# A change to a kernel

A Trainium2 kernel in Tile for eight cores. Each change is traced through the code before it is run; then its result is given, and at the end why.

## The inputs

From the reference program:

~~~python
kernel_name = 'mk_macaron_d1_jaxref_r8_d9d753'
~~~

The reference program's inputs, by name, type and shape, before any split over the cores:

~~~text
L0_attn_x: bfloat16 [32, 256, 128]
L0_attn_Wq: bfloat16 [128, 128]
L0_attn_Wk: bfloat16 [128, 128]
L0_attn_Wv: bfloat16 [128, 128]
L0_attn_Wo: bfloat16 [128, 128]
L0_attn_bo: bfloat16 [128]
L0_ffn_ln1_g: bfloat16 [128]
L0_ffn_ln1_b: bfloat16 [128]
L0_ffn_Wqkv: bfloat16 [128, 384]
L0_ffn_Wproj: bfloat16 [128, 128]
L0_ffn_ln2_g: bfloat16 [128]
L0_ffn_ln2_b: bfloat16 [128]
L0_ffn_Wgate: bfloat16 [128, 8]
L0_ffn_W1: bfloat16 [8, 128, 512]
L0_ffn_b1: bfloat16 [8, 512]
L0_ffn_W2: bfloat16 [8, 512, 128]
L0_ffn_b2: bfloat16 [8, 128]
~~~

## The kernel

This version passes the check below.

~~~python
import math
import ml_dtypes
import numpy as np
import concourse.bass as bass
from concourse import mybir
from concourse.kernels.custom_comms.mesh import tile_mesh_allgather_device
dt = mybir.dt
AF = mybir.ActivationFunctionType
ALU = mybir.AluOpType
AX = mybir.AxisListType
F32, F16, BF16 = dt.float32, dt.float16, dt.bfloat16
GROUP = [list(range(8))]
EPS = 1e-5
CAPACITY = 2048.0
def input_shard_spec():
    return {"L0_attn_x": (("core_a", "core_b", "hbm"), None, None)}
def _f32_consts():
    p = np.arange(128)
    f = (p % 64) // 8 % 4
    inv = (1.0 / 10000.0 ** (np.arange(0, 8, 2, dtype=np.float32) / np.float32(8.0))).astype(np.float32)
    ang = np.arange(256, dtype=np.float32)[None, :] * inv[f][:, None]
    cos, sin = np.cos(ang), np.sin(ang)
    sc = np.float32(1.0 / math.sqrt(8.0))
    expw = np.tile(8.0 - np.arange(8, dtype=np.float32), (128, 1))
    return np.concatenate([cos * sc, sin * sc, cos, sin, expw], axis=1).astype(np.float32)
def _bf16_consts():
    p = np.arange(128)
    ident = np.eye(128)
    tri = (p[:, None] <= p[None, :]).astype(np.float64)
    ones = np.ones((128, 128))
    return np.concatenate([ident, tri, ones], axis=1).astype(ml_dtypes.bfloat16)
BIG = 60000.0
def _f16_consts():
    sel = np.zeros((128, 4, 2, 64))
    for hp in range(2):
        sel[48 + hp, :, hp, :] = 1.0
    r = np.arange(64)
    sel[64:, :, :] = BIG * np.eye(64)[:, None, None, :]
    tq = np.zeros((128, 64))
    tk = np.zeros((128, 64))
    tq[64:] = -BIG * (r[None, :] < r[:, None])
    tk[64:] = -BIG * (r[None, :] > r[:, None])
    return np.concatenate([sel.reshape(128, 512), tq, tk], axis=1).astype(np.float16)
def kernel(tc, ins, outs):
    nc = tc.nc
    V, S, G, T = nc.vector, nc.scalar, nc.gpsimd, nc.tensor
    out = outs[0]
    PS = bass.MemoryType.PSUM
    cf_d = nc.inline_tensor(_f32_consts(), name="cf32")
    cb_d = nc.inline_tensor(_bf16_consts(), name="cbf16")
    rk_d = nc.inline_tensor(
        np.repeat((np.arange(8)[None, :] < np.arange(8)[:, None]).astype(np.float32), 8, axis=1), name="rkmask"
    )
    ch_d = nc.inline_tensor(_f16_consts(), name="cf16")
    with (
        tc.manual_schedule(engines={mybir.EngineType.PE, mybir.EngineType.Activation, mybir.EngineType.DVE}),
        tc.tile_pool(name="const", bufs=1) as cp,
        tc.tile_pool(name="state", bufs=1) as sp,
        tc.tile_pool(name="work", bufs=2) as wp,
        tc.tile_pool(name="small", bufs=3) as mp,
        tc.tile_pool(name="psm", bufs=2, space=PS) as psm,
        tc.tile_pool(name="pst", bufs=3, space=PS) as pst,
        tc.tile_pool(name="psx", bufs=2, space=PS) as psx,
        tc.tile_pool(name="pso", bufs=1, space=PS) as pso,
    ):
        cb = cp.tile([128, 128 * 3], BF16, name="cb")
        nc.scalar.dma_start(out=cb[:], in_=cb_d[:, :])
        xin = [cp.tile([128, 4, 128], BF16, name=f"xin{j}") for j in range(2)]
        xd = ins["L0_attn_x"][:, :, :].rearrange("b (q p) d -> p (b q) d", p=128)
        nc.sync.dma_start(out=xin[0][:], in_=xd[:, 0:4, :])
        rows = cp.tile([36, 128], BF16, name="rows")
        for i, k in enumerate(["L0_ffn_ln1_g", "L0_ffn_ln1_b", "L0_ffn_ln2_g", "L0_ffn_ln2_b"]):
            nc.sync.dma_start(out=rows[32 + i : 33 + i, :], in_=ins[k][:].rearrange("(o d) -> o d", o=1))
        nc.sync.dma_start(out=rows[0:32, :], in_=ins["L0_ffn_b1"][:, :].rearrange("e (c f) -> (e c) f", f=128))
        wqkv = cp.tile([128, 384], BF16, name="wqkv")
        nc.scalar.dma_start(out=wqkv[:], in_=ins["L0_ffn_Wqkv"][:, :])
        ch = cp.tile([128, 640], F16, name="ch")
        nc.scalar.dma_start(out=ch[:], in_=ch_d[:, :])
        cf = cp.tile([128, 1024 + 8], F32, name="cf")
        nc.scalar.dma_start(out=cf[:], in_=cf_d[:, :])
        nc.sync.dma_start(out=xin[1][:], in_=xd[:, 4:8, :])
        wproj = cp.tile([128, 128], BF16, name="wproj")
        nc.sync.dma_start(out=wproj[:], in_=ins["L0_ffn_Wproj"][:, :])
        wg = cp.tile([128, 8], BF16, name="wg")
        nc.sync.dma_start(out=wg[:], in_=ins["L0_ffn_Wgate"][:, :])
        bo = cp.tile([1, 128], BF16, name="bo")
        wa = cp.tile([128, 4, 128], BF16, name="wa")
        b2 = cp.tile([32, 4, 128], BF16, name="b2")
        rkm = cp.tile([128, 64], F32, name="rkm")
        w1 = cp.tile([128, 8, 512], BF16, name="w1")
        w2 = cp.tile([128, 8, 4, 128], BF16, name="w2")
        def load_rest():
            for e in range(0, 8, 2):
                nc.sync.dma_start(
                    out=w1[:, e : e + 2, :], in_=ins["L0_ffn_W1"][e : e + 2, :, :].rearrange("e d f -> d e f")
                )
                nc.sync.dma_start(
                    out=w2[:, e : e + 2, :, :],
                    in_=ins["L0_ffn_W2"][e : e + 2, :, :].rearrange("e (c f) d -> f e c d", f=128),
                )
                yield
            G.memset(b2[:], 0.0)
            for t in range(4):
                nc.sync.dma_start(out=b2[8 * t : 8 * t + 8, t, :], in_=ins["L0_ffn_b2"][:, :])
            yield
            pid = nc.sync.partition_id()
            nc.sync.dma_start(out=rkm[:], in_=rk_d[bass.ds(pid, 1), :].to_broadcast([128, 64]))
            yield
            for i, k in enumerate(["L0_attn_Wq", "L0_attn_Wk", "L0_attn_Wv", "L0_attn_Wo"]):
                nc.sync.dma_start(out=wa[:, i, :], in_=ins[k][:, :])
            nc.sync.dma_start(out=bo[:], in_=ins["L0_attn_bo"][:].rearrange("(o d) -> o d", o=1))
            yield
            for j in range(2):
                for hp in range(2):
                    G.tensor_copy(
                        perm(wap[:, j, :])[:, hp, :, :],
                        wa[:, j, :].rearrange("p (c h i) -> p h i c", h=2, i=8)[:, hp, :, :],
                    )
        tabs = (cf[:, 0:512], cf[:, 512:1024])
        expw = cf[:, 1024:1032]
        idb = cb[:, 0:128]
        trib = cb[:, 128:256]
        oneb = cb[:, 256:384]
        qd = [cp.tile([128, 2, 8, 256], F16, name=f"qd{j}") for j in range(3)]
        kz = [cp.tile([128, 8, 4, 2, 64], F16, name=f"kz{j}") for j in range(3)]
        kd = [cp.tile([128, 2, 8, 256], F16, name=f"kd{j}") for j in range(3)]
        qz = [cp.tile([128, 8, 4, 2, 64], F16, name=f"qz{j}") for j in range(3)]
        zsel = ch[:, 0:512].rearrange("p (o c) -> p o c", o=1).to_broadcast([128, 8, 512])
        def clear_copy(d):
            G.memset(d[:, 1, :, :].rearrange("p a t -> p (a t)").bitcast(F32), 0.0)
        def set_mask(eng, d, c0):
            m = ch[:, c0 : c0 + 64].rearrange("p (o c) -> p o c", o=1).to_broadcast([128, 32, 64])
            eng(d[:, 0, :, :].rearrange("p a (b t) -> p (a b) t", t=64), m)
        def set_select(eng, d):
            eng(d[:].rearrange("p a b h t -> p (a b h t)").rearrange("p (u c) -> p u c", c=512), zsel)
        nhalf = cp.tile([128, 8], F32, name="nhalf")
        V.memset(nhalf[:], -0.5)
        euler = cp.tile([128, 32], F32, name="euler")
        V.memset(euler[:], math.e)
        for d in (kd[0], kd[1]):
            clear_copy(d)
        id16 = cp.tile([128, 128], F16, name="id16")
        V.tensor_copy(id16[:], idb)
        id32 = cp.tile([128, 128], F32, name="id32")
        V.tensor_copy(id32[:], idb)
        scr = [nc.dram_tensor(f"scr{i}", [2, 2, 3, 8, 8, 256], F16) for i in range(12)]
        mscr = [nc.dram_tensor(f"mscr{i}", [2, 8, 4, 64], F16) for i in range(12)]
        vz = [cp.tile([128, 2, 4, 8, 18], F16, name=f"vz{j}") for j in range(2)]
        prob = [cp.tile([128, 6 * 512], F16, name=f"prob{i}") for i in range(2)]
        cols = cp.tile([128, 36], F32, name="cols")
        b1c = cols[:, 0:32].rearrange("p (e c) -> p e c", e=8)
        g1c, be1c, g2c, be2c = (cols[:, 32 + i : 33 + i] for i in range(4))
        perm = lambda a: a.rearrange("p (h i c) -> p h i c", h=2, i=8)
        wqr = cp.tile([128, 4, 128], BF16, name="wqr")
        wvf = cp.tile([128, 128], BF16, name="wvf")
        wap = cp.tile([128, 2, 128], BF16, name="wap")
        wv5 = wqkv[:].rearrange("p (c h s i) -> p s h i c", h=2, s=3, i=8)
        def prepare():
            set_mask(V.tensor_copy, kd[0], 576)
            yield
            prow = psm.tile([128, 36], BF16, tag="m", name="prow")
            T.transpose(prow[:], rows[:], idb[0:36, 0:36])
            V.tensor_copy(cols[:], prow[:])
            yield
            for j in (1, 0):
                r = perm(wqr[:, 2 * j + 1, :])
                for hp in range(2):
                    V.tensor_copy(perm(wqr[:, 2 * j, :])[:, hp, :, :], wv5[:, j, hp, :, :])
                    V.tensor_scalar(
                        out=r[:, hp, 0:4, :], in0=wv5[:, j, hp, 4:8, :], scalar1=-1.0, scalar2=None, op0=ALU.mult
                    )
                    V.tensor_copy(r[:, hp, 4:8, :], wv5[:, j, hp, 0:4, :])
            yield
            set_select(V.tensor_copy, qz[0])
            yield
            V.tensor_copy(
                wvf[:].rearrange("p (h i) -> p h i", i=8),
                wqkv[:].rearrange("p (h s i) -> p h s i", s=3, i=8)[:, :, 2, :],
            )
            for j in range(2):
                G.memset(vz[j][:].rearrange("p a b c d -> p (a b c d)").bitcast(F32), 0.0)
                for hp in range(2):
                    G.memset(vz[j][64 * hp : 64 * hp + 64, :, :, :, 9 * hp + 8 : 9 * hp + 9], 1.0)
            prepared.add(("m", 0))
            yield
            set_mask(V.tensor_copy, kd[1], 576)
            yield
            set_select(V.tensor_copy, qz[1])
            prepared.add(("m", 1))
            clear_copy(qd[0])
            yield
            set_mask(V.tensor_copy, qd[0], 512)
            yield
            set_select(V.tensor_copy, kz[0])
            prepared.add(("s", 0))
            clear_copy(qd[1])
            yield
            set_mask(V.tensor_copy, qd[1], 512)
            set_select(S.copy, kz[1])
            prepared.add(("s", 1))
            clear_copy(kd[2])
            yield
            set_mask(G.tensor_copy, kd[2], 576)
            set_select(S.copy, qz[2])
            prepared.add(("m", 2))
            yield
            clear_copy(qd[2])
            set_mask(G.tensor_copy, qd[2], 512)
            set_select(S.copy, kz[2])
            prepared.add(("s", 2))
            for t_ in prob:
                G.memset(t_[:, 2048:3072].bitcast(F32), 0.0)
            yield
        prepared = set()
        x = [sp.tile([128, 4, 128], F32, name=f"x{j}") for j in range(2)]
        xn = [sp.tile([128, 4, 128], F32, name=f"xn{j}") for j in range(2)]
        h2 = [sp.tile([128, 512], F16, name=f"h2_{j}") for j in range(2)]
        h2lo = [sp.tile([128, 512], F16, name=f"h2lo_{j}") for j in range(2)]
        saved = sp.tile([128, 8, 4, 128], F16, name="saved")
        clock, pending, beside = [0], [], []
        def later(n, fn):
            pending.append((clock[0] + n, fn))
        def slot():
            clock[0] += 1
            due = [e_ for e_ in pending if e_[0] <= clock[0]]
            for e_ in due:
                pending.remove(e_)
            for e_ in due:
                e_[1]()
            for g_ in list(beside):
                if next(g_, beside) is beside:
                    beside.remove(g_)
        def run(main):
            for _ in main:
                slot()
        def drain():
            while pending or beside:
                slot()
        def chain(*gens):
            for g_ in gens:
                yield from g_
        order = mybir.DependencyInfo(mybir.DependencyClass.NoSync, mybir.DependencyReason.DATA)
        def act(kind, *args, **kw):
            S.activation(*args, **kw)
        def stats(src, double):
            st = mp.tile([128, 2, 6], F32, tag="bst", name="bst")
            mv = mp.tile([128, 2, 2], F32, tag="mv", name="mv")
            for t in range(2):
                V.bn_stats(st[:, t, :], src[:, t, :])
            for t in range(2):
                V.bn_aggr(mv[:, t, :], st[:, t, :])
            ve = mp.tile([128, 2, 2], F32, tag="ve", name="ve")
            V.tensor_scalar(out=ve[:, 0, :], in0=mv[:, :, 1], scalar1=EPS, scalar2=None, op0=ALU.add)
            if double:
                V.tensor_scalar(
                    out=ve[:, 1, :], in0=mv[:, :, 1], scalar1=1.0 + EPS, scalar2=EPS * EPS, op0=ALU.mult, op1=ALU.add
                )
            n = 2 if double else 1
            r = mp.tile([128, 2, 2], F32, tag="r", name="r")
            G.tensor_tensor(
                out=r[:, 0:n, :], in0=ve[:, 0:n, :], in1=nhalf[:, 0 : 2 * n].rearrange("p (a t) -> p a t", t=2), op=ALU.pow
            )
            return mv, r, ve[:, 1, :]
        def normalize(dst, src, mv, r):
            nm = mp.tile([128, 2], F32, tag="nmr", name="nmr")
            V.scalar_tensor_tensor(out=nm[:], in0=mv[:, :, 0], scalar=-1.0, in1=r, op0=ALU.mult, op1=ALU.mult)
            for t in range(2):
                S.activation(dst[:, t, :], src[:, t, :], AF.Identity, bias=nm[:, t : t + 1], scale=r[:, t : t + 1])
        def turned(src):
            p = psm.tile([128, 256], F32, tag="m", name="ptr")
            for t in range(2):
                T.transpose(p[:, 128 * t : 128 * t + 128], src[:, t, :], id32[:])
            return p
        def affine(p, gcol, bcol):
            d32 = wp.tile([128, 256], F32, tag="d32", name="d32")
            if gcol is not None:
                S.activation(d32[:], p[:], AF.Identity, bias=bcol, scale=gcol)
            else:
                S.copy(d32[:], p[:])
            return d32
        def split(hi, lo, d32):
            V.tensor_copy(hi, d32[:])
            G.tensor_tensor(out=lo, in0=d32[:], in1=hi, op=ALU.subtract)
        LOAD, TURN = 13, 8
        SC = 1.0 / math.sqrt(8.0)
        flat = lambda a: a.rearrange("p (o f) -> p o f", o=1)
        max_done, score_done = {-3, -2, -1}, {-3, -2, -1}
        def wait(n):
            for _ in range(n):
                yield
        def front(A, b, fast=False):
            ly, rope = A["ly"], A["rope"]
            idx = 4 * ly + b
            j, bb = divmod(b, 2)
            while not A["ready"][b]:
                yield
            src = A["src"][j][:, 2 * bb : 2 * bb + 2, :]
            mv, r, w_ = stats(src, rope)
            yield from wait(1 if fast else 3)
            if rope:
                xh = xn[j][:, 2 * bb : 2 * bb + 2, :]
                A["scale"][b] = mp.tile([128, 2], F32, tag=f"scale{b}", name="scale")
                V.tensor_tensor(out=A["scale"][b][:], in0=w_, in1=r[:, 1, :], op=ALU.mult)
                V.tensor_tensor(out=A["scale"][b][:], in0=A["scale"][b][:], in1=r[:, 0, :], op=ALU.mult)
            else:
                xh = wp.tile([128, 2, 128], F32, tag="xh", name="xh")
            normalize(xh, src, mv, r[:, 1 if rope else 0, :])
            yield from wait(1 if fast else 4)
            p = turned(xh)
            yield
            d32 = affine(p, g1c if rope else None, be1c)
            yield
            h16 = wp.tile([128, 256], F16, tag="h16", name="h16")
            hlo = wp.tile([128, 256], F16, tag="hlo", name="hlo")
            split(h16[:], hlo[:], d32)
            yield from wait(1 if fast else 3)
            hl = wp.tile([128, 2, 3, 256], F16, tag="hl", name="hl")
            sd = scr[idx]
            def store(w):
                (V if fast else G).tensor_copy(hl[:, w, 2 if w else 1, :], hl[:, w, 0, :])
                for hp in range(2):
                    nc.sync.dma_start(
                        out=sd[w, hp, :, :, :, :].rearrange("s i c t -> (i c) s t"), in_=hl[64 * hp : 64 * hp + 64, w, :, :]
                    )
            if rope:
                for w in (1, 0):
                    p = psm.tile([128, 2, 256], F32, tag="m", name="pq")
                    for i in range(2):
                        T.matmul(p[:, i, :], wqr[:, 2 * w + i, :], h16[:], start=i == 0, stop=False)
                    for i in range(2):
                        T.matmul(p[:, i, :], wqr[:, 2 * w + i, :], hlo[:], start=False, stop=i == 1)
                    yield
                    t1 = wp.tile([128, 2, 256], F32, tag="t1", name="t1")
                    t3 = wp.tile([128, 256], F32, tag="t3", name="t3")
                    V.tensor_tensor(out=t1[:], in0=p[:], in1=tabs[w].rearrange("p (a t) -> p a t", a=2), op=ALU.mult)
                    (V if fast else G).tensor_tensor(out=t3[:], in0=t1[:, 0, :], in1=t1[:, 1, :], op=ALU.add)
                    if not fast:
                        yield
                    V.tensor_copy(hl[:, w, 0, :], t3[:])
                    (V if fast else G).tensor_tensor(
                        out=hl[:, w, 1 if w else 2, :], in0=t3[:], in1=hl[:, w, 0, :], op=ALU.subtract
                    )
                    store(w)
            else:
                p = psm.tile([128, 2, 256], F32, tag="m", name="pq")
                for i in range(2):
                    T.matmul(p[:, i, :], wap[:, i, :], h16[:], start=i == 0, stop=False)
                for i in range(2):
                    T.matmul(p[:, i, :], wap[:, i, :], hlo[:], start=False, stop=i == 1)
                yield
                for w in (1, 0):
                    f = 1.0 if w else SC
                    S.mul(hl[:, w, 0, :], p[:, w, :], f)
                    V.scalar_tensor_tensor(
                        out=hl[:, w, 1 if w else 2, :], in0=p[:, w, :], scalar=f, in1=hl[:, w, 0, :],
                        op0=ALU.mult, op1=ALU.subtract,
                    )
                    store(w)
            A["stored"].add(b)
            yield
            pv = psm.tile([128, 2, 128], F32, tag="m", name="pv")
            for t in range(2):
                T.matmul(
                    pv[:, t, :], h16[:, 128 * t : 128 * t + 128], wvf[:] if rope else wa[:, 2, :], start=t == 0, stop=t == 1
                )
            yield
            for hp in range(2):
                for kp in range(2):
                    S.copy(
                        vz[j][64 * hp : 64 * hp + 64, bb, kp::2, :, 9 * hp : 9 * hp + 8],
                        pv[64 * kp : 64 * kp + 64, :, :].rearrange("p k (c h i) -> p k c h i", h=2, i=8)[:, :, :, hp, :],
                    )
        def load_maxima(A, b):
            idx = 4 * A["ly"] + b
            while b not in A["stored"] or idx - 3 not in max_done or ("m", idx % 3) not in prepared:
                yield
            n, sd = idx % 3, scr[idx]
            for hp in range(2):
                nc.sync.dma_start(
                    out=kd[n][8 * hp : 8 * hp + 8, :, :, :].rearrange("p c a t -> p c (a t)"),
                    in_=flat(sd[1, hp, 0, :, :, :].rearrange("i c t -> i (c t)")).to_broadcast([8, 2, 2048]),
                )
                nc.sync.dma_start(
                    out=qz[n][8 * hp : 8 * hp + 8, :, :, hp, :],
                    in_=sd[0, hp, 0, :, :, :].rearrange("i c (b t) -> i c b t", b=4),
                )
            A["loaded"][b] = clock[0]
        def load_scores(A, b):
            idx = 4 * A["ly"] + b
            while b not in A["loaded"] or idx - 3 not in score_done or ("s", idx % 3) not in prepared:
                yield
            n, sd = idx % 3, scr[idx]
            nc.sync.dma_start(
                out=qd[n][0:48, :, :, :].rearrange("p c a t -> p c (a t)"),
                in_=flat(sd[0, :, :, :, :, :].rearrange("h s i c t -> (h s i) (c t)")).to_broadcast([48, 2, 2048]),
            )
            for hp in range(2):
                nc.sync.dma_start(
                    out=kz[n][24 * hp : 24 * hp + 24, :, :, hp, :],
                    in_=sd[1, hp, :, :, :, :].rearrange("s i c (b t) -> (s i) c b t", b=4),
                )
            A["front"][b] = clock[0]
        def since(A, key, b, n):
            return b in A[key] and clock[0] >= A[key][b] + n
        def maxima(A, b):
            while not since(A, "loaded", b, LOAD) or 4 * A["ly"] + b - 3 not in score_done:
                yield
            for n in range(10):
                max_bank(A, b, n)
                yield
        raws = {}
        def max_bank(A, b, n):
            ly = A["ly"]
            m_ = (4 * ly + b) % 3
            gg, p = divmod(n, 5)
            if n == 0:
                raws[b] = mp.tile([128, 2, 5, 8], F32, tag="raw", name="raw")
            raw = raws[b]
            mx = psx.tile([128, 512], F32, tag="mx", name="mx")
            jobs = [(p, 3, 0), (p, 2, 256), (p, 0, 448)] if p < 4 else [(c, 1, 128 * c) for c in range(4)]
            for x_, (c, i, o) in enumerate(jobs):
                c += 4 * gg
                lw = qz[m_][:, c, i, :, :].rearrange("p h t -> p (h t)")
                if i:
                    T.matmul(
                        mx[:, o : o + 64 * i], lw, kd[m_][:, 1, c, 0 : 64 * i], start=x_ == 0, stop=False
                    )
                t0 = 64 * i
                T.matmul(
                    mx[:, o + 64 * i : o + 64 * i + 64], lw, kd[m_][:, 0, c, t0 : t0 + 64],
                    start=False, stop=x_ == len(jobs) - 1,
                )
            V.tensor_reduce(
                out=raw[:, gg, p, :], in_=mx[:].rearrange("p (s k) -> p s k", k=64), axis=AX.X, op=ALU.max, negate=True
            )
            if n == 9:
                nm = mp.tile([128, 2, 4, 4], F16, tag="nm", name="nm")
                G.tensor_copy(nm[:, :, :, 0], raw[:, :, 0:4, 7])
                V.tensor_reduce(out=nm[:, :, :, 3], in_=raw[:, :, 0:4, 0:4], axis=AX.X, op=ALU.min)
                V.tensor_reduce(out=nm[:, :, :, 2], in_=raw[:, :, 0:4, 4:7], axis=AX.X, op=ALU.min)
                V.tensor_reduce(
                    out=nm[:, :, :, 1], in_=raw[:, :, 4, :].rearrange("p g (c s) -> p g c s", s=2), axis=AX.X, op=ALU.min
                )
                ms = mscr[4 * ly + b]
                def turn():
                    pn = psm.tile([32, 128], F16, tag="m", name="pn")
                    T.transpose(pn[:], nm[:].rearrange("p g c i -> p (g c i)"), id16[:])
                    nmT = mp.tile([32, 128], F16, tag="nmT", name="nmT")
                    S.copy(nmT[:], pn[:])
                    G.dma_start(
                        out=ms[:, :, :, :].rearrange("h c i q -> (c i) h q"), in_=nmT[:].rearrange("p (h q) -> p h q", h=2)
                    )
                    G.dma_start(
                        out=qd[m_][48:50, :, :, :].rearrange("p c a t -> p c (a t)"),
                        in_=flat(ms[:, :, :, :].rearrange("h c i q -> h (c i q)")).to_broadcast([2, 2, 2048]),
                    )
                    A["maxed"][b] = clock[0]
                    max_done.add(4 * ly + b)
                later(3, turn)
        def score_bank(A, b, gg, p, pr):
            m_ = (4 * A["ly"] + b) % 3
            st = pst.tile([128, 512], F32, tag="st", name="st")
            if p < 4:
                jobs = [(p, 0, 0, 1, 0), (p, 0, 1, 3, 64), (p, 1, 2, 2, 256), (p, 2, 2, 1, 384), (p, 2, 3, 1, 448)]
            else:
                jobs = [(c, kb, kb, 1, 128 * c + 32 * (kb - 1)) for c in range(4) for kb in (1, 3)]
            for x_, (c, kb, qb, n, o) in enumerate(jobs):
                c += 4 * gg
                t0 = 64 * qb
                T.matmul(
                    st[:, o : o + 64 * n], kz[m_][:, c, kb, :, :].rearrange("p h t -> p (h t)"),
                    qd[m_][:, 0 if kb == qb else 1, c, t0 : t0 + 64 * n], start=x_ == 0, stop=x_ == len(jobs) - 1,
                )
            if p < 4:
                act("exp", pr[:, 512 * p : 512 * p + 512], st[:], AF.Exp)
            else:
                zp = pr[:, 2048:3072].rearrange("p (s z q) -> p s z q", z=2, q=64)
                act("exp", zp[:, :, 1, :], st[:].rearrange("p (s q) -> p s q", q=64), AF.Exp)
        def pv_pair(b, gg, p, pr, po):
            j, bb = divmod(b, 2)
            c = 4 * gg + p
            o, z = 512 * p, 2048 + 256 * p
            first = c == 0
            for qt, kb, o_ in (
                (0, 0, o), (0, 1, z), (1, 0, o + 128), (1, 1, o + 256), (1, 2, o + 384), (1, 3, z + 128),
            ):
                T.matmul(
                    po[:, qt, c, :], pr[:, o_ : o_ + 128], vz[j][:, bb, kb, c, :], start=first, stop=c == 7 and kb == 3,
                )
                first = False
        def weigh(b, po, wo, bias, emit):
            po4 = po[:].rearrange("p a c (h i) -> p a (c h) i", h=2)
            rl = mp.tile([128, 2, 16, 1], F32, tag="rl", name="rl")
            V.reciprocal(rl[:], po4[:, :, :, 8:9])
            on = wp.tile([128, 2, 16, 8], F16, tag="on", name="on")
            V.tensor_tensor(out=on[:], in0=po4[:, :, :, 0:8], in1=rl[:].to_broadcast([128, 2, 16, 8]), op=ALU.mult)
            def turn():
                pt = psm.tile([128, 256], F16, tag="m", name="pt")
                for qb in range(2):
                    T.transpose(pt[:, 128 * qb : 128 * qb + 128], on[:, qb, :, :].rearrange("p h i -> p (h i)"), id16[:])
                oT = wp.tile([128, 256], F16, tag="oT", name="oT")
                S.copy(oT[:], pt[:])
                def out_():
                    py = psm.tile([128, 2, 128], F32, tag="m", name="py")
                    for qb in range(2):
                        T.matmul(py[:, qb, :], oT[:, 128 * qb : 128 * qb + 128], wo, start=qb == 0, stop=qb == 1 and bias is None)
                    if bias is not None:
                        T.matmul(
                            py[:], oneb[0:1, :], bias.rearrange("p (o d) -> p o d", o=1).to_broadcast([1, 2, 128]),
                            start=False, stop=True,
                        )
                    emit(b, py)
                later(2 if b == 3 else 3, out_)
            later(2 if b == 3 else 4, turn)
        def scores(A, seqs, prev=None):
            po = A.get("po")
            for u in range(2 * seqs[0], 2 * seqs[-1] + 2):
                b, gg = divmod(u, 2)
                while not since(A, "front", b, LOAD) or not since(A, "maxed", b, TURN):
                    yield
                pr = prob[u % 2]
                for p in range(5):
                    score_bank(A, b, gg, p, pr)
                    if gg == 1 and p == 4:
                        score_done.add(4 * A["ly"] + b)
                    weigh_step(A, p)
                    yield
                A["prev"] = (b, gg, pr)
        def scores_end(A):
            for p in range(4):
                weigh_step(A, p)
                yield
        def weigh_step(A, p):
            if A.get("prev") is None or p == 4:
                return
            b, gg, pr = A["prev"]
            if gg == 0 and p == 0:
                A["po"] = pso.tile([128, 2, 8, 18], F32, tag="po", name="po")
            pv_pair(b, gg, p, pr, A["po"])
            if p == 3:
                A["prev"] = None
                if gg == 1:
                    weigh(b, A["po"], A["wo"], A["bias"], A["emit"])
        def tl(tag, dtype=F32):
            return mp.tile([128, 4, 8], dtype, tag=tag, name=tag)
        bc = lambda a: a.rearrange("p (t o) -> p t o", o=1).to_broadcast([128, 4, 8])
        ew = expw.rearrange("p (o e) -> p o e", o=1).to_broadcast([128, 4, 8])
        def onehot(src, mxv, tag):
            w = tl(tag + "w")
            V.tensor_tensor(out=w[:], in0=src, in1=bc(mxv), op=ALU.is_equal)
            V.tensor_tensor(out=w[:], in0=w[:], in1=ew, op=ALU.mult)
            wm = mp.tile([128, 4], F32, tag=tag + "m", name=tag + "m")
            V.tensor_reduce(out=wm[:], in_=w[:], axis=AX.X, op=ALU.max)
            oh = tl(tag + "o")
            V.tensor_tensor(out=oh[:], in0=w[:], in1=bc(wm[:]), op=ALU.is_equal)
            return oh
        def route(j, pg, chosen, done):
            lg = tl("lg")
            V.tensor_copy(lg[:], pg[:])
            mx1 = mp.tile([128, 4], F32, tag="mx1", name="mx1")
            V.tensor_reduce(out=mx1[:], in_=lg[:], axis=AX.X, op=ALU.max)
            ex = tl("ex")
            V.tensor_tensor(out=ex[:], in0=lg[:], in1=bc(mx1[:]), op=ALU.subtract)
            ee = tl("ee")
            oh1 = onehot(lg[:], mx1[:], "o1")
            l2 = tl("l2")
            V.scalar_tensor_tensor(out=l2[:], in0=oh1[:], scalar=-3e38, in1=lg[:], op0=ALU.mult, op1=ALU.add)
            mx2 = mp.tile([128, 4], F32, tag="mx2", name="mx2")
            V.tensor_reduce(out=mx2[:], in_=l2[:], axis=AX.X, op=ALU.max)
            oh2 = onehot(l2[:], mx2[:], "o2")
            mkb = mp.tile([128, 4, 8], BF16, tag=f"mkb{j}", name="mkb")
            V.tensor_tensor(out=mkb[:], in0=oh1[:], in1=oh2[:], op=ALU.add)
            chosen(mkb)
            def gates():
                sm = mp.tile([128, 4], F32, tag="sm", name="sm")
                V.tensor_reduce(out=sm[:], in_=ee[:], axis=AX.X, op=ALU.add)
                rs_ = mp.tile([128, 4], F32, tag="rs_", name="rs_")
                V.reciprocal(rs_[:], sm[:])
                ge = mp.tile([128, 4, 8], F32, tag=f"ge{j}", name="ge")
                V.tensor_tensor(out=ge[:], in0=ee[:], in1=bc(rs_[:]), op=ALU.mult)
                V.tensor_tensor(out=ge[:], in0=ge[:], in1=mkb[:], op=ALU.mult)
                done(ge)
            def power():
                G.tensor_tensor(out=ee[:], in0=euler[:].rearrange("p (t e) -> p t e", t=4), in1=ex[:], op=ALU.pow)
                later(11, gates)
            later(3, power)
        def ffn(ly, finish, ready, src):
            A = {
                "ly": ly, "rope": True, "wo": wproj[:], "bias": None, "ready": ready, "src": src,
                "stored": set(), "loaded": {}, "front": {}, "maxed": {}, "scale": {},
            }
            ge, mkb, kept = {}, {}, {}
            def emit(b, py):
                j, bb = divmod(b, 2)
                xs = xn[j][:, 2 * bb : 2 * bb + 2, :]
                cs = slice(256 * bb, 256 * bb + 256)
                for t in range(2):
                    V.scalar_tensor_tensor(
                        out=xs[:, t, :], in0=xs[:, t, :], scalar=A["scale"][b][:, t : t + 1], in1=py[:, t, :],
                        op0=ALU.mult, op1=ALU.add,
                    )
                mv, r, _ = stats(xs, False)
                box = {}
                def s1():
                    box["xh"] = wp.tile([128, 2, 128], F32, tag="xh", name="xh")
                    normalize(box["xh"], xs, mv, r[:, 0, :])
                def s2():
                    box["p"] = turned(box["xh"])
                def s3():
                    box["d"] = affine(box["p"], g2c, be2c)
                def s4():
                    split(h2[j][:, cs], h2lo[j][:, cs], box["d"])
                    if bb == 1:
                        A["h2"].add(j)
                def s5():
                    pg = psm.tile([128, 4, 8], F32, tag="m", name="pg")
                    for t in range(4):
                        ts_ = slice(128 * t, 128 * t + 128)
                        T.matmul(pg[:, t, :], h2[j][:, ts_], wg[:], start=t == 0, stop=False)
                    for t in range(4):
                        ts_ = slice(128 * t, 128 * t + 128)
                        T.matmul(pg[:, t, :], h2lo[j][:, ts_], wg[:], start=False, stop=t == 3)
                    later(1, lambda: route(j, pg, lambda m_: mkb.update({j: m_}), lambda g_: ge.update({j: g_})))
                for n, fn in zip((2, 4, 5, 6) if b == 3 else (3, 7, 8, 9), (s1, s2, s3, s4)):
                    later(n, fn)
                if bb == 1:
                    later(9 if b == 3 else 13, s5)
            A["emit"], A["h2"] = emit, set()
            def settle():
                while len(mkb) < 2:
                    yield
                yield from wait(10)
                tot = psm.tile([128, 8], F32, tag="m", name="tot")
                for t in range(8):
                    T.matmul(tot[:], oneb, mkb[t // 4][:, t % 4, :], start=t == 0, stop=t == 7)
                mine = mp.tile([128, 8], F32, tag="mine", name="mine")
                V.tensor_copy(mine[:], tot[:])
                every = mp.tile([128, 8, 8], F32, tag="every", name="every")
                tile_mesh_allgather_device(tc, every[:], mine[:], "R p f -> S p R f", replica_groups=GROUP)
                yield
                pcs = []
                for j in range(2):
                    pc = psm.tile([128, 4, 8], F32, tag="m", name="pc")
                    T.matmul(pc[:], trib, mkb[j][:], start=True, stop=False)
                    for d in range(1, 4):
                        T.matmul(pc[:, d:4, :], oneb, mkb[j][:, 0 : 4 - d, :], start=False, stop=j == 0 and d == 3)
                    if j:
                        for t in range(4):
                            T.matmul(
                                pc[:], oneb, mkb[0][:, t : t + 1, :].to_broadcast([128, 4, 8]), start=False, stop=t == 3
                            )
                    cn = mp.tile([128, 4, 8], F32, tag=f"cn{j}", name="cn")
                    V.tensor_copy(cn[:], pc[:])
                    pcs.append(cn)
                    yield
                for _ in range(16):
                    yield
                while len(ge) < 2:
                    yield
                wev = mp.tile([128, 8, 8], F32, tag="wev", name="wev")
                V.tensor_tensor(out=wev[:], in0=every[:], in1=rkm[:].rearrange("p (r e) -> p r e", r=8), op=ALU.mult)
                off = mp.tile([128, 8], F32, tag="off", name="off")
                V.tensor_reduce(out=off[:], in_=wev[:].rearrange("p r e -> p e r"), axis=AX.X, op=ALU.add)
                lim = mp.tile([128, 1, 8], F32, tag="lim", name="lim")
                V.tensor_scalar(out=lim[:, 0, :], in0=off[:], scalar1=-1.0, scalar2=CAPACITY, op0=ALU.mult, op1=ALU.add)
                keep = {}
                for j in (1, 0):
                    keep[j] = tl(f"keep{j}")
                    V.tensor_tensor(out=keep[j][:], in0=pcs[j][:], in1=lim[:].to_broadcast([128, 4, 8]), op=ALU.is_le)
                    gk = mp.tile([128, 4, 8], F32, tag=f"gk{j}", name="gk")
                    V.tensor_tensor(out=gk[:], in0=ge[j][:], in1=keep[j][:], op=ALU.mult)
                    kept[j] = gk
                yield
                kp = mp.tile([128, 4, 8], F16, tag="kp", name="kp")
                V.tensor_copy(kp[:], keep[0][:])
                for j in (1, 0):
                    pgt = psm.tile([32, 128], F32, tag="m", name="pgt")
                    T.transpose(pgt[:], kept[j][:].rearrange("p t e -> p (t e)"), id32[:])
                    geT = mp.tile([32, 128], F16, tag=f"geT{j}", name="geT")
                    V.tensor_copy(geT[:], pgt[:])
                    yield
                    if j == 0:
                        while A["saved"] < 8:
                            yield
                        for e in range(0, 8, 2):
                            V.tensor_tensor(
                                out=saved[:, e : e + 2, :, :], in0=saved[:, e : e + 2, :, :],
                                in1=kp[:, :, e : e + 2].rearrange("p t (e o) -> p e t o", o=1).to_broadcast([128, 2, 4, 128]),
                                op=ALU.mult,
                            )
                            yield
                    pb2 = psm.tile([128, 4, 128], F32, tag="m", name="pb2")
                    T.matmul(pb2[:], geT[:], b2[:], start=True, stop=j == 1)
                    if j == 0:
                        for e in range(8):
                            T.matmul(pb2[:], id16[:], saved[:, e, :, :], start=False, stop=e == 7)
                        yield
                    V.tensor_tensor(out=xn[j][:], in0=xn[j][:], in1=pb2[:], op=ALU.add)
                    yield
                finish(0)
            A["settle"], A["saved"] = settle, 0
            def moe():
                units = [(j, e) for j in range(2) for e in range(8)]
                pe = None
                for i in range(17):
                    if i < 16:
                        j, e = units[i]
                        while j not in A["h2"]:
                            yield
                        hm = prob[i % 2][:, 0:2048].rearrange("p (c t) -> p c t", c=4)
                    if i:
                        pj, pe_ = units[i - 1]
                        phm = prob[(i - 1) % 2][:, 0:2048].rearrange("p (c t) -> p c t", c=4)
                        while pj not in (ge if pj == 0 else kept):
                            yield
                        pe = psx.tile([128, 4, 128], F32, tag="mx", name="pe")
                    for c in range(4):
                        if i < 16:
                            ph = pst.tile([128, 512], F32, tag="st", name="ph")
                            T.matmul(ph[:], w1[:, e, 128 * c : 128 * c + 128], h2[j][:], start=True, stop=True)
                            S.activation(hm[:, c, :], ph[:], AF.Gelu, bias=b1c[:, e, c : c + 1])
                        if i:
                            for f in range(4):
                                T.matmul(
                                    pe[:, c, :], phm[:, f, 128 * c : 128 * c + 128], w2[:, pe_, f, :],
                                    start=c == 0 and f == 0, stop=c == 3 and f == 3,
                                )
                            if c == 3 and pj == 0:
                                V.tensor_tensor(
                                    out=saved[:, pe_, :, :], in0=pe[:],
                                    in1=ge[0][:, :, pe_ : pe_ + 1].to_broadcast([128, 4, 128]), op=ALU.mult,
                                )
                                A["saved"] += 1
                            elif c == 3:
                                for t in range(4):
                                    V.scalar_tensor_tensor(
                                        out=xn[1][:, t, :], in0=pe[:, t, :], scalar=kept[1][:, t, pe_ : pe_ + 1],
                                        in1=xn[1][:, t, :], op0=ALU.mult, op1=ALU.add,
                                    )
                        yield
                finish(1)
            A["moe"] = moe
            return A
        def finish_first(j):
            V.scalar_tensor_tensor(out=x[j][:], in0=xn[j][:], scalar=0.5, in1=xin[j][:], op0=ALU.mult, op1=ALU.add)
            for bb in range(2):
                A2["ready"][2 * j + bb] = True
        def emit_mid(b, py):
            j, bb = divmod(b, 2)
            xs = x[j][:, 2 * bb : 2 * bb + 2, :]
            V.tensor_tensor(out=xs, in0=xs, in1=py[:], op=ALU.add)
            A3["ready"][b] = True
        od = out[:, :, :].rearrange("(r b) (q p) d -> p r (b q) d", r=8, p=128)
        def finish_last(j):
            xo = sp.tile([128, 512], BF16, name=f"xo{j}")
            V.scalar_tensor_tensor(
                out=xo[:].rearrange("p (t d) -> p t d", t=4), in0=xn[j][:], scalar=0.5, in1=x[j][:],
                op0=ALU.mult, op1=ALU.add,
            )
            gat = kd[j][:].rearrange("p a c t -> p (a c t)").rearrange("p (r f) -> p r f", r=8).bitcast(BF16)
            tile_mesh_allgather_device(tc, gat, xo[:], "R p f -> S p R f", replica_groups=GROUP)
            for r in range(8):
                nc.sync.dma_start(
                    out=od[:, r, 4 * j : 4 * j + 4, :], in_=gat[:, r, :].rearrange("p (t d) -> p t d", t=4)
                )
        A1 = ffn(0, finish_first, [True] * 4, xin)
        A2 = {
            "ly": 1, "rope": False, "wo": wa[:, 3, :], "bias": bo[0:1, :], "emit": emit_mid, "ready": [False] * 4,
            "src": x, "stored": set(), "loaded": {}, "front": {}, "maxed": {}, "scale": {},
        }
        A3 = ffn(2, finish_last, [False] * 4, x)
        beside.append(prepare())
        beside.append(front(A1, 1, fast=True))
        run(front(A1, 0, fast=True))
        layers = [(A, b) for A in (A1, A2, A3) for b in range(4)]
        beside.append(chain(*(load_maxima(*l) for l in layers)))
        beside.append(chain(*(load_scores(*l) for l in layers)))
        beside.append(chain(front(A1, 2), front(A1, 3)))
        beside.append(load_rest())
        run(maxima(A1, 0))
        run(maxima(A1, 1))
        for k in range(2):
            beside.append(chain(*(front(A, b) for A in (A2, A3) for b in (k, 2 + k))))
        beside.append(chain(*(maxima(*l) for l in layers[2:])))
        run(scores(A1, range(4)))
        beside.append(scores_end(A1))
        beside.append(A1["settle"]())
        run(A1["moe"]())
        run(scores(A2, range(4)))
        beside.append(scores_end(A2))
        run(scores(A3, range(4)))
        beside.append(scores_end(A3))
        beside.append(A3["settle"]())
        run(A3["moe"]())
        drain()
~~~

## The check

Each version is built for the chip and then run in the instruction-level simulator with its race detector on. The run must end, and the outputs must be finite and agree with the reference within bounds. A version can fail by a data race, a semaphore race, a deadlock, NaN or inf, wrong values, a read of memory that it has not written, or a refusal by the build. The simulator fills memory that was never written with NaN and refuses most reads of bytes that still belong to an earlier tile. Tile gives a tile its slot at its first write; tiles of one tag take their slots in the order in which the code first writes them, while other ready work may be reordered; a deadlock over slots is found when the kernel is built. The race detector takes semaphore waits and drains, with what follows from them, as order. Queue order serves between TensorE's matmuls and transposes, except in the row-tile case below; on another engine it does not order a compute instruction's write after an earlier compute instruction's read, whatever the distance. It also counts as data races, when nothing orders them, two engines on one PSUM bank and 32-partition quadrant, reads included; two matmuls from different row tiles of one tiling mode into one bank and quadrant; and two Pool instructions in which different Q7 cores both read or both write the same 16 partitions, the cores being counted from each operand's start partition. A wait on an engine's compute instruction covers its earlier compute instructions. Most reads of SBUF or PSUM bytes last written under another tensor's name are refused, padding included.

## Change 1, to the kernel above

~~~diff
--- before.py
+++ after.py
@@ -196,17 +196,17 @@
             clear_copy(qd[1])
             yield
             set_mask(V.tensor_copy, qd[1], 512)
-            set_select(S.copy, kz[1])
+            set_select(V.tensor_copy, kz[1])
             prepared.add(("s", 1))
             clear_copy(kd[2])
             yield
             set_mask(G.tensor_copy, kd[2], 576)
-            set_select(S.copy, qz[2])
+            set_select(V.tensor_copy, qz[2])
             prepared.add(("m", 2))
             yield
             clear_copy(qd[2])
             set_mask(G.tensor_copy, qd[2], 512)
-            set_select(S.copy, kz[2])
+            set_select(V.tensor_copy, kz[2])
             prepared.add(("s", 2))
             for t_ in prob:
                 G.memset(t_[:, 2048:3072].bitcast(F32), 0.0)
@@ -278,9 +278,9 @@
             else:
                 S.copy(d32[:], p[:])
             return d32
-        def split(hi, lo, d32):
+        def split(hi, lo, d32, eng=G):
             V.tensor_copy(hi, d32[:])
-            G.tensor_tensor(out=lo, in0=d32[:], in1=hi, op=ALU.subtract)
+            eng.tensor_tensor(out=lo, in0=d32[:], in1=hi, op=ALU.subtract)
         LOAD, TURN = 13, 8
         SC = 1.0 / math.sqrt(8.0)
         flat = lambda a: a.rearrange("p (o f) -> p o f", o=1)
@@ -299,12 +299,13 @@
             yield from wait(1 if fast else 3)
             if rope:
                 xh = xn[j][:, 2 * bb : 2 * bb + 2, :]
+            else:
+                xh = wp.tile([128, 2, 128], F32, tag="xh", name="xh")
+            normalize(xh, src, mv, r[:, 1 if rope else 0, :])
+            if rope:
                 A["scale"][b] = mp.tile([128, 2], F32, tag=f"scale{b}", name="scale")
                 V.tensor_tensor(out=A["scale"][b][:], in0=w_, in1=r[:, 1, :], op=ALU.mult)
                 V.tensor_tensor(out=A["scale"][b][:], in0=A["scale"][b][:], in1=r[:, 0, :], op=ALU.mult)
-            else:
-                xh = wp.tile([128, 2, 128], F32, tag="xh", name="xh")
-            normalize(xh, src, mv, r[:, 1 if rope else 0, :])
             yield from wait(1 if fast else 4)
             p = turned(xh)
             yield
@@ -312,17 +313,42 @@
             yield
             h16 = wp.tile([128, 256], F16, tag="h16", name="h16")
             hlo = wp.tile([128, 256], F16, tag="hlo", name="hlo")
-            split(h16[:], hlo[:], d32)
+            split(h16[:], hlo[:], d32, V if fast else G)
             yield from wait(1 if fast else 3)
             hl = wp.tile([128, 2, 3, 256], F16, tag="hl", name="hl")
             sd = scr[idx]
-            def store(w):
-                (V if fast else G).tensor_copy(hl[:, w, 2 if w else 1, :], hl[:, w, 0, :])
+            def send(w, a, b_):
                 for hp in range(2):
                     nc.sync.dma_start(
-                        out=sd[w, hp, :, :, :, :].rearrange("s i c t -> (i c) s t"), in_=hl[64 * hp : 64 * hp + 64, w, :, :]
-                    )
-            if rope:
+                        out=sd[w, hp, a:b_, :, :, :].rearrange("s i c t -> (i c) s t"),
+                        in_=hl[64 * hp : 64 * hp + 64, w, a:b_, :],
+                    )
+            def store(w):
+                G.tensor_copy(hl[:, w, 2 if w else 1, :], hl[:, w, 0, :])
+                send(w, 0, 3)
+            if fast:
+                ps, ts = {}, {}
+                for w in (1, 0):
+                    ps[w] = p = psm.tile([128, 2, 256], F32, tag="m", name="pq")
+                    for i in range(2):
+                        T.matmul(p[:, i, :], wqr[:, 2 * w + i, :], h16[:], start=i == 0, stop=False)
+                    for i in range(2):
+                        T.matmul(p[:, i, :], wqr[:, 2 * w + i, :], hlo[:], start=False, stop=i == 1)
+                for w in (1, 0):
+                    t1 = wp.tile([128, 2, 256], F32, tag="t1", name="t1")
+                    ts[w] = t3 = wp.tile([128, 256], F32, tag="t3", name="t3")
+                    V.tensor_tensor(out=t1[:], in0=ps[w][:], in1=tabs[w].rearrange("p (a t) -> p a t", a=2), op=ALU.mult)
+                    V.tensor_tensor(out=t3[:], in0=t1[:, 0, :], in1=t1[:, 1, :], op=ALU.add)
+                    V.tensor_copy(hl[:, w, 0, :], t3[:])
+                    send(w, 0, 1)
+                A["stored"].add(b)
+                yield
+                yield
+                for w in (1, 0):
+                    V.tensor_tensor(out=hl[:, w, 1 if w else 2, :], in0=ts[w][:], in1=hl[:, w, 0, :], op=ALU.subtract)
+                    V.tensor_copy(hl[:, w, 2 if w else 1, :], hl[:, w, 0, :])
+                    send(w, 1, 3)
+            elif rope:
                 for w in (1, 0):
                     p = psm.tile([128, 2, 256], F32, tag="m", name="pq")
                     for i in range(2):
@@ -333,11 +359,10 @@
                     t1 = wp.tile([128, 2, 256], F32, tag="t1", name="t1")
                     t3 = wp.tile([128, 256], F32, tag="t3", name="t3")
                     V.tensor_tensor(out=t1[:], in0=p[:], in1=tabs[w].rearrange("p (a t) -> p a t", a=2), op=ALU.mult)
-                    (V if fast else G).tensor_tensor(out=t3[:], in0=t1[:, 0, :], in1=t1[:, 1, :], op=ALU.add)
-                    if not fast:
-                        yield
+                    G.tensor_tensor(out=t3[:], in0=t1[:, 0, :], in1=t1[:, 1, :], op=ALU.add)
+                    yield
                     V.tensor_copy(hl[:, w, 0, :], t3[:])
-                    (V if fast else G).tensor_tensor(
+                    G.tensor_tensor(
                         out=hl[:, w, 1 if w else 2, :], in0=t3[:], in1=hl[:, w, 0, :], op=ALU.subtract
                     )
                     store(w)
@@ -357,6 +382,7 @@
                     )
                     store(w)
             A["stored"].add(b)
+            A["split"].add(b)
             yield
             pv = psm.tile([128, 2, 128], F32, tag="m", name="pv")
             for t in range(2):
@@ -387,7 +413,7 @@
             A["loaded"][b] = clock[0]
         def load_scores(A, b):
             idx = 4 * A["ly"] + b
-            while b not in A["loaded"] or idx - 3 not in score_done or ("s", idx % 3) not in prepared:
+            while b not in A["loaded"] or b not in A["split"] or idx - 3 not in score_done or ("s", idx % 3) not in prepared:
                 yield
             n, sd = idx % 3, scr[idx]
             nc.sync.dma_start(
@@ -587,7 +613,7 @@
         def ffn(ly, finish, ready, src):
             A = {
                 "ly": ly, "rope": True, "wo": wproj[:], "bias": None, "ready": ready, "src": src,
-                "stored": set(), "loaded": {}, "front": {}, "maxed": {}, "scale": {},
+                "stored": set(), "split": set(), "loaded": {}, "front": {}, "maxed": {}, "scale": {},
             }
             ge, mkb, kept = {}, {}, {}
             def emit(b, py):
@@ -766,7 +792,7 @@
         A1 = ffn(0, finish_first, [True] * 4, xin)
         A2 = {
             "ly": 1, "rope": False, "wo": wa[:, 3, :], "bias": bo[0:1, :], "emit": emit_mid, "ready": [False] * 4,
-            "src": x, "stored": set(), "loaded": {}, "front": {}, "maxed": {}, "scale": {},
+            "src": x, "stored": set(), "split": set(), "loaded": {}, "front": {}, "maxed": {}, "scale": {},
         }
         A3 = ffn(2, finish_last, [False] * 4, x)
         beside.append(prepare())
~~~

### Trace

1. The hunks in order:
 - `prepare`: the `set_select` calls for `kz[1]`, `qz[2]` and `kz[2]` move from `S.copy` to `V.tensor_copy`. SBUF only.
 - `split`: gains `eng=G`, the engine that writes `lo`.
 - `front`, normalize: `normalize` now precedes the two scale products. Tags `scale{b}`, `r`, `ve`, `nmr`.
 - `front`, split call: `V if fast else G`.
 - `front`, `store`/`send`: the DMA takes a part range `a:b_`; the non-fast copy is fixed to G.
 - `front`, new `fast` branch: two `pq` tiles (tag `m`, `psm`), two `t1` and two `t3` tiles (tags `t1`, `t3`, pool `wp`), `hl`, early `stored`, two yields, then the remainders.
 - rope branch: only the G forms remain.
 - `A["split"]`: a set in all three dictionaries, filled after the branch, tested in `load_scores`.

2. `prepare` hunk. `set_select(V.tensor_copy, kz[1])` reads `ch` through `zsel` and writes a fp16 tile. Source and destination are SBUF, 128 partitions starting at 0, and both inner views are [8, 512]. `qz[0]`, `qz[1]` and `kz[0]` are filled with the same call and shape. The later DMA into `kz` rows depends on this write through tile tracking, and `prepared.add` follows the write in code. This closes as legal; it only moves work to DVE.

3. `split` on V. `eng.tensor_tensor(out=lo, in0=d32[:], in1=hi, op=ALU.subtract)` has two SBUF inputs that both start at partition 0, fp32 and fp16, with fp16 out. `hi` was written by the preceding V instruction, and the Trainium skill says such a same-engine read needs a semaphore, not just queue order; Tile tracks the overlap and emits it. Closed.

4. Scale after normalize. Does the later use find `w_` and `r` still alive? `w_` is `ve[:, 1, :]` and `r` is an `mp` tile with three slots. Between the `stats` of one front and its products there is one yield. In that gap the other fast front calls `stats` once, which makes two live tiles out of three. `nm` gains no longer life. `xh` is `xn`, which the products do not touch. Closed.

5. `send` shapes. For `send(w, 0, 1)` the source is `hl[64*hp:64*hp+64, w, 0:1, :]`, [64, 1, 256]; the destination `sd[w, hp, 0:1]` is [1, 8, 8, 256] viewed as (i c)=64, s=1, t=256. For `send(w, 1, 3)` both sides have s=2. The three parts are covered once each. `load_maxima` reads only part 0 (`sd[1, hp, 0, ...]` and `sd[0, hp, 0, ...]`), so early `stored` suffices. `load_scores` reads all three parts and now waits for `split`. Are the later parts issued before `load_scores` issues its read? `A["split"].add(b)` comes after both `send(w, 1, 3)` calls. Closed.

6. PSUM tag `m`, two slots. The fast branch holds both: `ps[1]` and `ps[0]`. The previous holders are the `ptr` tiles of fronts 0 and 1, each read by `affine` one section after its write. With the sections counted in step 7, both `affine` calls (section 4) precede the `pq` matmuls (section 6). Front 0's V reads of both `pq` tiles come in the same section as their writes, so front 1's `pq` matmuls wait for V instructions earlier in DVE order. Each `pq` tile is 2 × 256 × 4 = 2048 bytes, one bank. Closed.

7. Slot counts of `t1` and `t3`. Before the change each `t3` was last read in the section that wrote it on the fast path. Now `ts[w]` survives two yields. Do the two fast fronts interleave inside that window? The callers are `beside.append(front(A1, 1, fast=True))` and `run(front(A1, 0, fast=True))`. `run` does `for _ in main: slot()`, and `slot` advances each member of `beside` once. So the order is front 0 section k, `prepare` section k, front 1 section k.
 Counting sections in `front` with `fast`, where `ready` is `[True] * 4`, so no early yield:
 - section 1: stats; `wait(1)`.
 - section 2: normalize, scale; `wait(1)`.
 - section 3: `turned`; yield.
 - section 4: `affine`; yield.
 - section 5: `split`; `wait(1)`.
 - section 6: `pq`, `t1`, `t3`, part 0 sends; yield.
 - section 7: nothing; yield.
 - section 8: subtracts that read `ts[w]`, copies, sends.

8. Running `t3` by hand. Pool `wp` has `bufs=2` and the tag is given explicitly as `"t3"`.
 - Front 0, section 6, w=1: the first `t3` is written on V and takes slot 0.
 - Front 0, section 6, w=0: the second `t3` takes slot 1.
 - Front 1, section 6, w=1, emitted in the `slot()` that follows: `V.tensor_tensor(out=t3[:], in0=t1[:, 0, :], ...)` is the first write of a third `t3`. It needs slot 0 or 1.
 - Slot 0 is released only after `V.tensor_tensor(out=hl[:, w, 1 if w else 2, :], in0=ts[w][:], ...)` of front 0 with w=1, and slot 1 after the same line with w=0. Both are in section 8 of front 0, emitted two `slot()` calls later.

9. Could the readers move ahead of the blocked writer? The reader and the writer are both V instructions, and `tc.manual_schedule(engines={PE, Activation, DVE})` names DVE, so its order is the code's. The third `t3` write then stands in front of the reads that would free its slot. It waits for a release that depends on an instruction behind it in its own queue. If manual scheduling did allow a reorder, the reads need only front 0's data, but the printed context names DVE precisely to fix the order.

10. Could the third tile be spared? `fast=True` is passed to both fronts, the sections match one for one, and no `while` delays front 1. The non-fast users of `t3` (fronts 2 and 3) come later and are irrelevant. `t1` does not have the fault: each `t1` is last read by the add in the loop trip that wrote it, so front 1's `t1` waits on earlier V work. `hl` is one tile per front, two in all, matching `bufs=2`. `h16` and `hlo` likewise are one per front. Only `t3` needs four live tiles from two slots.

11. Remaining places. `A["split"]` exists in `ffn`'s dictionary and in `A2`, so no missing key. The non-fast rope path keeps its write-read order with G. The `else` branch for A2 is untouched apart from `store`, whose copy on G reads and writes SBUF.

12. Weighing. The only fault found is the cycle over tag `t3`: front 1's first `t3` write, ahead in DVE order of front 0's last `t3` reads, with both slots held. It follows from the code order and is met when slots are assigned, before any simulated access. The forecast is a deadlock found by the build.

Verdict before the run: it deadlocks (chance of passing: 4 in 100).

### Result

The version deadlocked.

~~~text
concourse.bass_interp.DeadlockException: Deadlock detected!
Tile t3_303 (needed by I-305, InstTensorTensor from kernel.py::341) is waiting for a slot of tag 't3' (without tag= or offset=, a tile's tag is its name) of pool 'work' (bufs=2); all of that tag's slots are held by t3_277, t3_284.
If the tiles on a line above must be live at the same time, raise bufs= for their tag or give some of them another tag.
Core 0, ins I-306, InstTensorCopy from kernel.py::342 deadlocked waiting for instruction I-305, InstTensorTensor from kernel.py::341 to complete in instruction I-306
Core 0, ins I-307, InstDMACopy from kernel.py::322 deadlocked waiting for instruction I-306, InstTensorCopy from kernel.py::342 to complete in instruction I-307
Core 0, ins I-308, InstDMACopy from kernel.py::322 deadlocked waiting for instruction I-306, InstTensorCopy from kernel.py::342 to complete in instruction I-308
Core 0, ins I-311, InstTensorTensor from kernel.py::340 deadlocked waiting for instruction I-306, InstTensorCopy from kernel.py::342 to start in instruction I-311
Core 0, ins I-312, InstTensorTensor from kernel.py::341 deadlocked waiting for instruction I-311, InstTensorTensor from kernel.py::340 to complete in instruction I-312
Core 0, ins I-312, InstTensorTensor from kernel.py::341 deadlocked waiting for instruction I-305, InstTensorTensor from kernel.py::341 to start in instruction I-312
Core 0, ins I-313, InstTensorCopy from kernel.py::342 deadlocked waiting for instruction I-312, InstTensorTensor from kernel.py::341 to complete in instruction I-313
Core 0, ins I-316, InstTensorCopy from kernel.py::135 deadlocked waiting for i
~~~

## Trying a fix

Steps 7 to 10 found this fault. I-305 (line 341) is front 1's w=1 add in step 8, `t3_303` its tile; `t3_277` and `t3_284` are front 0's two. The repair must supply four slots; one tag per `w` does so. The printed message is cut.

~~~diff
--- before.py
+++ after.py
@@ -337,5 +337,5 @@
                 for w in (1, 0):
                     t1 = wp.tile([128, 2, 256], F32, tag="t1", name="t1")
-                    ts[w] = t3 = wp.tile([128, 256], F32, tag="t3", name="t3")
+                    ts[w] = t3 = wp.tile([128, 256], F32, tag="t3" if w else "t3q", name="t3")
                     V.tensor_tensor(out=t1[:], in0=ps[w][:], in1=tabs[w].rearrange("p (a t) -> p a t", a=2), op=ALU.mult)
                     V.tensor_tensor(out=t3[:], in0=t1[:, 0, :], in1=t1[:, 1, :], op=ALU.add)
~~~

Each tag now serves one tile of front 0 and one of front 1, two tiles in two slots, so no add waits on a later subtract. Fronts 2 and 3 take `t3` after both subtracts. The new tag costs 2 KiB per partition; the printed tiles come to about 199 KiB, against about 208 usable. The tags `m`, `t1` and `hl` are freed by earlier code. A fault hidden behind the deadlock remains the main risk. Chance of passing: 87 in 100.

The patched version passed the check.

The run confirms that one tag per `w` ends the deadlock and that the tiles fit. The patched version was not run on a chip. The patch cures the fault, adds no order and keeps the two-yield delay, for 2 KiB more per partition. "The repair must supply four slots" is too strict: moving the subtracts ahead of the yields, behind the part 0 sends, would also free front 0's slots before front 1 claims them. The hunks passed only together; none is proven alone.

## Why change 1 failed

Deciding rule, from the message and the code: an in-order engine cannot wait for a slot that only its own later instruction frees.

In the passing kernel each fast `t3` was last read in the section that wrote it, so the release of a slot always preceded the next claim on it.

On a chip. The build stops while the instructions are being ordered, so no program exists and nothing reaches a chip.

The trace in hindsight. The forecast was right, and by the real cause. Step 8 decided it, with step 7's section count and step 9's queue order. The count in step 8, "emitted two `slot()` calls later", holds when taken from front 0's section 6; only one further `slot()` call follows the one that emits front 1's write. Step 4's single `yield` between `stats` and the products holds for the fast fronts only: the other fronts wait three sections there. Its conclusion stands, because the products stay in the section that calls `normalize`, as before the change.

Step 9's claim that DVE keeps code order rested on the name `manual_schedule`, with a hedge on reordering; the deadlock bears it out. Step 10's count of four live tiles is borne out by the patched version, which gives them four slots and passes. Its list of the non-fast users of `t3` leaves out the four fronts of `A3`, which also run the rope branch, later still. No second fault showed.

To carry over. When a change splits a step so that a tile stays live across `yield`s, count the live tiles of its tag over all generators interleaved there against `bufs`, and where they exceed it, check that on a manually scheduled engine the reads that free a slot come before the first write that reuses it.
